# A change to a kernel

A Trainium2 kernel in raw Bass. Each change is traced through the code before it is run; then its result is given, and at the end why.

## The inputs

From the reference program:

~~~python
kernel_name = 'mk_vit_tower_d1_tok_img768_r4_924ded'
~~~

The reference program's inputs, by name, type and shape:

~~~text
x: float32 [8, 3, 128, 128]
L0_tok_gamma: float32 [3840]
L0_tok_beta: float32 [3840]
L0_tok_W: float32 [3840, 192]
L0_tok_b: float32 [192]
L0_attn_W_in: float32 [902, 192]
L0_attn_conv_w: float32 [512, 1, 4]
L0_attn_conv_b: float32 [512]
L0_attn_dt_bias: float32 [6]
L0_attn_A_log: float32 [6]
L0_attn_D_param: float32 [6]
L0_attn_norm_w: float32 [384]
L0_attn_W_out: float32 [192, 384]
L0_ffn_Ws: float32 [192, 9]
L0_ffn_bs: float32 [9]
L0_ffn_W1: float32 [9, 192, 768]
L0_ffn_b1: float32 [9, 768]
L0_ffn_W2: float32 [9, 768, 192]
L0_ffn_b2: float32 [9, 192]
~~~

## The kernel

This version passes the check below. Parts that the changes do not touch are left out, as marked.

~~~python
import concourse.bass as bass
from concourse import mybir
from contextlib import ExitStack
FP32 = mybir.dt.float32
I32 = mybir.dt.int32
U32 = mybir.dt.uint32
ALU = mybir.AluOpType
ACT = mybir.ActivationFunctionType
AX = mybir.AxisListType
P = 128
TOKENS, D = 512, 192
TILES = TOKENS // P
IMGS, SEQ = 8, 64
HALF = (slice(0, TOKENS // 2), slice(TOKENS // 2, TOKENS))
PATCH, CH = 16, 3
SHIFTS = 5
FEATS = PATCH * PATCH * CH * SHIFTS
EXT = PATCH + 2
KT = 8
QUADS = 4
QW = P // QUADS
DH = D // 2
DI, DS, NH, HD = 384, 64, 6, 64
NC4 = (DI + 2 * DS) // P
TAPS = 4
XB = (0, 1, 2, 0)
YB = (3, 1, 2, 0)
NE, FF = 9, 768
NR = NE - 1
FC = FF // P
FG = FC // 2
KB = D - P
OVER = (TOKENS - 1) // P
SLOTS = NR + OVER
STEPS = TILES + NR
WARM = (4, 5, 3, 3)
EPS = 1e-5
C_ID, C_STRICT, C_CUM = 0, P, 2 * P
C_IOTA = C_CUM + SEQ
C_BEFORE = C_IOTA + 16
C_LANE = C_BEFORE + P
C_TOK = C_LANE + P
C_N = C_TOK + TILES + 1
V_GAMMA, V_BETA = 0, SHIFTS * KT
V_TOKB = 2 * SHIFTS * KT
V_CW = V_TOKB + D
V_CB = V_CW + NC4 * TAPS
V_DTB = V_CB + NC4
V_ALOG = V_DTB + NH
V_DPAR = V_ALOG + NH
V_NW = V_DPAR + NH
V_BS = V_NW + DI // P
V_MULT = V_BS + NE
V_N = V_MULT + KT
def vit_tower(nc, xT_d, wtok_d, const_d, vec_d, win_d, wout_d, ws_d, b2_d, w1a_d, w1b_d, w2_d, rows_d, base_d, out_d):
    ctx = ExitStack()
    with ctx:
        def sb(name, shape, dt=FP32):
            return ctx.enter_context(nc.sbuf_tensor(name, shape, dt))
        def sem(name):
            return ctx.enter_context(nc.semaphore(name))
        cst = sb("cst", [P, C_N])
        vec = sb("vec", [P, V_N])
        win = sb("win", [DH, 2, 2 * DI + 2 * DS + NH])
        wout = sb("wout", [P, DI // P, D])
        ws = sb("ws", [P, 2, QW])
        b2 = sb("b2", [NE, D])
        w1a = sb("w1a", [P, NE, FF])
        w1b = sb("w1b", [P, NE, FG, P])
        b1r = sb("b1r", [NE, FF])
# ... lines 71 to 74 left out
        ones = sb("ones", [P, P])
# ... lines 76 to 80 left out
        def view(*dims):
            n = 1
            for d in dims:
                n *= d
            a = arena[:, place[0]:place[0] + n]
            place[0] += n
            if len(dims) == 2:
                a = a.rearrange("p (a b) -> p a b", b=dims[1])
            if len(dims) == 3:
                a = a.rearrange("p (a b c) -> p a b c", b=dims[1], c=dims[2])
            return a
# ... lines 92 to 102 left out
        E = view(TILES, DI)
# ... lines 104 to 107 left out
        M = view(TILES, NH * P).rearrange("p t (h l) -> p t h l", l=P)
# ... lines 109 to 112 left out
        y_s = view(4, D)
        hb = view(4, D + 1)
        pos1 = view(TILES, P)
        coefT = view(TOKENS)[0:NE]
        h = sb("h", [P, TILES, D + 2])
        u = sb("u", [P, TILES, D])
        uT = sb("uT", [P, 2, TOKENS])
# ... lines 120 to 134 left out
        lg = sb("lg", [P, TILES, NE])
        ex = sb("ex", [P, TILES, NE])
        oh = sb("oh", [P, TILES, NE])
        coef = sb("coef", [P, TILES, NE])
        m4 = sb("m4", [P, TILES])
        p4 = sb("p4", [P, TILES])
        gate_first = sb("gate_first", [P, TILES])
        cnt = sb("cnt", [P, 2, TILES, NR])
        tot = sb("tot", [P, NR])
        more = sb("more", [P, NR, OVER])
        need = sb("need", [P, NR])
        end = sb("end", [P, NR])
        shift = sb("shift", [P, NR])
        rank = sb("rank", [P, 2, TILES])
        slot = sb("slot", [P, TILES])
        slot_u = sb("slot_u", [P, TILES], U32)
        slot_hi = sb("slot_hi", [P, TILES], I32)
        slot_lo = sb("slot_lo", [P, TILES], I32)
        f_hi = sb("f_hi", [P, TILES])
        f_lo = sb("f_lo", [P, TILES])
        tile1 = sb("tile1", [P, TILES, SLOTS])
        tok_u = sb("tok_u", [P, SLOTS], U32)
        tok_w = sb("tok_w", [P, SLOTS], U32)
        tok_f = sb("tok_f", [P, SLOTS])
# ... lines 159 to 162 left out
        ps = ctx.enter_context(nc.psum_tensor("ps", [P, 8, 512], FP32))
        ident = cst[:, C_ID:C_ID + P]
        strict = cst[:, C_STRICT:C_STRICT + P]
        cum = cst[:, C_CUM:C_CUM + SEQ]
        iota = cst[:, C_IOTA:C_IOTA + NE]
        before = cst[:, C_BEFORE:C_BEFORE + P]
# ... lines 169 to 175 left out
        router_loaded = sem("router_loaded")
# ... lines 177 to 238 left out
        u2T_ready = [sem(f"u2T_ready{i}") for i in range(2)]
        u2T_doubled = sem("u2T_doubled")
        logits_ready = sem("logits_ready")
        logits_less_max = sem("logits_less_max")
        exp_ready = sem("exp_ready")
        choice_ready = sem("choice_ready")
        shares_ready = sem("shares_ready")
        shares_turned = sem("shares_turned")
        coefT_ready = sem("coefT_ready")
        ranks_ready = sem("ranks_ready")
        slots_ready = sem("slots_ready")
        slot_tokens_ready = sem("slot_tokens_ready")
        indices_ready = sem("indices_ready")
        overflow_known = sem("overflow_known")
        rows_stored = sem("rows_stored")
        base_stored = sem("base_stored")
        out_stored = sem("out_stored")
# ... lines 256 to 264 left out
        down_ready = sem("down_ready")
        result_ready = sem("result_ready")
        biases_ready = sem("biases_ready")
        biases_added = sem("biases_added")
        dve_done = sem("dve_done")
        act_done = sem("act_done")
        def expert(j):
            return j + 1 if j < NR else 0
        def l1_bank(j, f):
            return 2 * ((j + 1) % 2) + f % 2
        def l1_cols(f):
            return slice(f // 2 * P, (f // 2 + 1) * P)
# ... lines 277 to 280 left out
        def _(sp):
            sp.dma_start(vec[:], vec_d).then_inc(vec_loaded, 16)
            for t in range(KT):
                sp.dma_start(wtok[:, t], wtok_d[t]).then_inc(wtok_loaded[t], 16)
            sp.dma_start(win[:], win_d).then_inc(win_loaded, 16)
            sp.dma_start(wout[:], wout_d).then_inc(wout_loaded, 16)
            sp.dma_start(ws[:], ws_d).then_inc(router_loaded, 16)
            sp.dma_start(b2[:], b2_d).then_inc(router_loaded, 16)
            sp.dma_start(b1r[:], w1b_d[:, KB]).then_inc(b1_loaded, 16)
            for e in range(NE):
                sp.dma_start(w1a[:, e], w1a_d[e]).then_inc(expert_loaded[e], 16)
                for half in range(2):
                    sp.dma_start(w1b[half * KB:(half + 1) * KB, e],
                                 low_rows(w1b_d[e, 0:KB])[half]).then_inc(expert_loaded[e], 16)
                sp.dma_start(w2[:, e], w2_d[e]).then_inc(expert_loaded[e], 16)
            sp.wait_ge(u2_ready, TILES)
            sp.dma_start(rows_d.rearrange("(i p) d -> p i d", p=P), u[:]).then_inc(rows_stored, 16)
            sp.wait_ge(result_ready, TILES)
            sp.dma_start(base_d.rearrange("(i p) d -> p i d", p=P), h[:, :, 0:D + 1]).then_inc(base_stored, 16)
            sp.dma_start(out_d.rearrange("(i p) d -> p i d", p=P), h[:, :, 0:D]).then_inc(out_stored, 16)
            sp.wait_ge(overflow_known, 1)
            spare = sp.value_load(who_i[0:1, OVER:OVER + 1], min_val=0, max_val=OVER)
            for o in range(OVER):
                with sp.If(spare < OVER - o):
                    e = sp.value_load(who_i[0:1, o:o + 1], min_val=1, max_val=NR)
                    sp.wait_ge(down_ready, STEPS + o if o else TILES)
                    sp.dma_start(w1a[:, 0], w1a_d[bass.ds(e, 1)]).then_inc(overflow_loaded, 16)
                    for half in range(2):
                        low = w1b_d[bass.ds(e, 1), 0:KB].rearrange("o k f -> (o k) f")
                        sp.dma_start(w1b[half * KB:(half + 1) * KB, 0], low_rows(low)[half]).then_inc(overflow_loaded, 16)
                    sp.dma_start(w2[:, 0], w2_d[bass.ds(e, 1)]).then_inc(overflow_loaded, 16)
            sp.wait_ge(out_stored, 16)
        @block.gpsimd
        def _(pool):
            pool.memset(ones[:], 1.0).then_inc(ones_set, 1)
            pool.memset(eps[:], EPS).then_inc(eps_set, 1)
            pool.memset(mean[:], 1.0 / QW).then_inc(mean_set, 1)
            for t in range(1, KT):
                pool.wait_ge(squares_ready, t + 1)
                if t > 1:
                    pool.wait_ge(squares_added, t - 1)
                first = xT2[:, 0] if t == 1 else partx[:]
                pool.tensor_tensor(partx[:], first, xT2[:, t], ALU.add).then_inc(squares_added, 1)
            pool.wait_ge(vec_loaded, 16)
            pool.wait_ge(wout_loaded, 16)
# ... lines 326 to 356 left out
            def gather(j):
                if j >= NR:
                    pool.wait_ge(rows_turned, j - NR + 1)
                pool.indirect_dma_start(xg[:, j % NR], None, rows_d,
                                        bass.IndirectOffsetOnAxis(ap=tok_u[:, j:j + 1], axis=0)
                                        ).then_inc(rows_gathered[j % NR], 16)
            def gather_base(j):
                if j >= 4:
                    pool.wait_ge(result_ready, TILES + j - 3)
                pool.indirect_dma_start(hb[:, j % 4], None, base_d,
                                        bass.IndirectOffsetOnAxis(ap=tok_u[:, j:j + 1], axis=0)
                                        ).then_inc(base_gathered[j % 4], 16)
            def scatter(j):
                pool.wait_ge(result_ready, TILES + j + 1)
                pool.indirect_dma_start(out_d, bass.IndirectOffsetOnAxis(ap=tok_w[:, j:j + 1], axis=0),
                                        y_s[:, j % 4], None, bounds_check=TOKENS - 1, oob_is_err=False
                                        ).then_inc(scattered[j % 4], 16)
            pool.wait_ge(rows_stored, 16)
            pool.wait_ge(indices_ready, 1)
            for j in range(NR):
                gather(j)
            pool.wait_ge(base_stored, 16)
            for j in range(4):
                gather_base(j)
            pool.wait_ge(out_stored, 16)
            for j in range(NR):
                scatter(j)
                if j + 4 < NR:
                    gather_base(j + 4)
            pool.wait_ge(overflow_known, 1)
            spare = pool.value_load(who_i[0:1, OVER:OVER + 1], min_val=0, max_val=OVER)
            for o in range(OVER):
                with pool.If(spare < OVER - o):
# ... lines 390 to 397 left out
        def _(act):
            done = [0]
            def link(ins):
                done[0] += 1
                ins.then_inc(act_done, 1)
                act.wait_ge(act_done, done[0])
# ... lines 404 to 508 left out
            def hidden0(f):
                act.wait_ge(hidden0_ready, f // 2 + 1)
                act.activation(hT0[:, f], ps[:, f % 4], ACT.Gelu, bias=b1[:, 0, f:f + 1]).then_inc(gelu0_ready, 1)
            def hidden(j, bias):
                act.wait_ge(hidden_ready, j + 1)
                if j >= 2:
                    act.wait_ge(down_ready, TILES + j - 1)
                for f in range(FC):
                    last = act.activation(hT[:, j % 2, f * P:(f + 1) * P], ps[:, l1_bank(j, f), l1_cols(f)], ACT.Gelu,
                                          bias=bias[:, f:f + 1])
                last.then_inc(gelu_ready, 1)
            act.wait_ge(b1_ready, 1)
            for f in range(FC):
                hidden0(f)
                if f == 3:
                    act.wait_ge(shares_turned, 1)
                    act.activation(coefT[:], ps[0:NE, 6], ACT.Copy).then_inc(coefT_ready, 1)
            for j in range(NR):
                hidden(j, b1[:, j + 1])
            spare = act.value_load(who_i[0:1, OVER:OVER + 1], min_val=0, max_val=OVER)
# ... lines 529 to 537 left out
        def _(dve):
            done = [0]
            def link(ins):
                done[0] += 1
                ins.then_inc(dve_done, 1)
                dve.wait_ge(dve_done, done[0])
# ... lines 544 to 687 left out
            for half, bank in enumerate((5, 7)):
                dve.wait_ge(u2_turned, half + 1)
                dve.tensor_copy(uT[0:KB, 1, HALF[half]], ps[0:KB, bank, HALF[0]]).then_inc(u2T_ready[half], 1)
            dve.wait_ge(logits_ready, 1)
            logit_rows = ps[:, 7, 0:P].rearrange("p (t e) -> p t e", e=QW)[:, :, 0:NE]
            bsb = vec[:, V_BS:V_BS + NE].unsqueeze(1).to_broadcast([P, TILES, NE])
            iob = iota.unsqueeze(1).to_broadcast([P, TILES, NE])
            def wide(a):
                return a.unsqueeze(2).to_broadcast([P, TILES, NE])
            link(dve.tensor_tensor(lg[:], logit_rows, bsb, ALU.add))
            link(dve.tensor_reduce(m4[:], lg[:], AX.X, ALU.max))
            dve.tensor_tensor(lg[:], lg[:], wide(m4[:]), ALU.subtract).then_inc(logits_less_max, 1)
            dve.wait_ge(logits_less_max, 1)
            link(dve.tensor_scalar(oh[:], lg[:], 0.0, -float(NE), ALU.is_equal, ALU.mult))
            link(dve.tensor_tensor(oh[:], oh[:], iob, ALU.add))
            link(dve.tensor_reduce(m4[:], oh[:], AX.X, ALU.min))
            link(dve.tensor_scalar(m4[:], m4[:], float(NE), None, ALU.add))
            dve.tensor_tensor(oh[:], iob, wide(m4[:]), ALU.is_equal).then_inc(choice_ready, 1)
            dve.wait_ge(exp_ready, 1)
            link(dve.tensor_reduce(s4[:], ex[:], AX.X, ALU.add))
            link(dve.reciprocal(p4[:], s4[:]))
            link(dve.tensor_tensor(coef[:], oh[:], wide(p4[:]), ALU.mult))
            link(dve.tensor_scalar(s4[:], p4[:], -1.0, 1.0, ALU.mult, ALU.add))
            dve.tensor_tensor(coef[:, :, 0], coef[:, :, 0], s4[:], ALU.add).then_inc(shares_ready, 1)
            link(dve.tensor_tensor(gate_first[:], p4[:], oh[:, :, 0], ALU.mult))
            link(dve.tensor_tensor(h[:, :, D], p4[:], gate_first[:], ALU.subtract))
            dve.wait_ge(ranks_ready, 1)
            link(dve.tensor_copy(cnt[:], ps[:, 7, 0:2 * TILES * NR].rearrange("p (a t e) -> p a t e", a=2, e=NR)))
            link(dve.tensor_reduce(tot[:], cnt[:, 1].rearrange("p t e -> p e t"), AX.X, ALU.add))
            totb = tot[:].unsqueeze(2).to_broadcast([P, NR, OVER])
            full = iota[:, 1:OVER + 1].unsqueeze(1).to_broadcast([P, NR, OVER])
            link(dve.tensor_scalar(tot[:], tot[:], 1.0 / P, None, ALU.mult))
            link(dve.tensor_tensor(more[:], totb, full, ALU.is_gt))
            link(dve.tensor_reduce(need[:], more[:], AX.X, ALU.add))
            link(dve.tensor_tensor_scan(end[:], ones[:, 0:NR], need[:], 0.0, ALU.mult, ALU.add))
            link(dve.tensor_tensor(shift[:], end[:], need[:], ALU.subtract))
            link(dve.tensor_tensor(shift[:], shift[:], iota[:, 0:NR], ALU.subtract))
            link(dve.tensor_scalar(shift[:], shift[:], float(P), float(P * (NR - 1)), ALU.mult, ALU.add))
            for i in range(1, TILES):
                link(dve.tensor_tensor(cnt[:, 1, i], cnt[:, 1, i - 1], cnt[:, 1, i], ALU.add))
            link(dve.tensor_tensor(cnt[:, 0, 1:], cnt[:, 0, 1:], cnt[:, 1, :TILES - 1], ALU.add))
            link(dve.tensor_tensor(cnt[:, 0], cnt[:, 0], oh[:, :, 1:NE], ALU.mult))
            shiftb = shift[:].unsqueeze(1).to_broadcast([P, TILES, NR])
            link(dve.tensor_tensor(cnt[:, 1], shiftb, oh[:, :, 1:NE], ALU.mult))
            link(dve.tensor_reduce(rank[:], cnt[:], AX.X, ALU.add))
            link(dve.scalar_tensor_tensor(slot[:], rank[:, 0], float(P), rank[:, 1], ALU.is_ge, ALU.mult))
            link(dve.tensor_tensor(slot[:], slot[:], rank[:, 0], ALU.add))
            link(dve.scalar_tensor_tensor(slot[:], m4[:], float(P), slot[:], ALU.mult, ALU.add))
            link(dve.tensor_scalar(slot[:], slot[:], -float(P), 0.0, ALU.add, ALU.max))
            link(dve.tensor_copy(slot_u[:], slot[:]))
            link(dve.tensor_scalar(slot_hi[:], slot_u[:].bitcast(I32), 7, None, ALU.arith_shift_right))
            link(dve.tensor_scalar(slot_lo[:], slot_u[:].bitcast(I32), P - 1, None, ALU.bitwise_and))
            link(dve.tensor_copy(f_lo[:], slot_lo[:]))
            link(dve.scalar_tensor_tensor(f_hi[:], oh[:, :, 0], float(SLOTS + 1), slot_hi[:], ALU.mult, ALU.add))
            io_s = cst[:, C_IOTA:C_IOTA + SLOTS].unsqueeze(1).to_broadcast([P, TILES, SLOTS])
            link(dve.tensor_tensor(tile1[:], io_s, f_hi[:].unsqueeze(2).to_broadcast([P, TILES, SLOTS]), ALU.is_equal))
            for i in range(TILES):
                link(dve.tensor_scalar(tile1[:, i], tile1[:, i], cst[:, C_TOK + i:C_TOK + i + 1], None, ALU.mult))
            for i in range(TILES):
                dve.tensor_scalar(pos1[:, i], cst[:, C_LANE:C_LANE + P], f_lo[:, i:i + 1], None,
                                  ALU.is_equal).then_inc(slots_ready, 1)
            def first_result(i):
                dve.wait_ge(down_ready, i + 1)
                dve.wait_ge(biases_added, i + 1)
                dve.scalar_tensor_tensor(h[:, i, 0:D], ps[:, 4 + i % 2, 0:D], coef[:, i, 0:1], h[:, i, 0:D],
                                         ALU.mult, ALU.add).then_inc(result_ready, 1)
            def last_biases(n):
                dve.wait_ge(biases_ready, n + 1)
                for i in (2 * n, 2 * n + 1):
                    dve.tensor_tensor(h[:, i, 0:D], h[:, i, 0:D], ps[:, 6, i % 2 * 256:i % 2 * 256 + D],
                                      ALU.add).then_inc(biases_added, 1)
            last_biases(0)
            first_result(0)
            dve.wait_ge(slot_tokens_ready, 1)
            tok1 = ps[:, 7, 128:128 + SLOTS]
            link(dve.tensor_scalar(tok_f[:], tok1, 0.0, cst[:, C_TOK + TILES:C_TOK + TILES + 1],
                                   ALU.is_equal, ALU.mult))
            link(dve.tensor_scalar(tok_u[:], tok1, -1.0, 0.0, ALU.add, ALU.max))
            link(dve.scalar_tensor_tensor(tok_f[:], tok1, -1.0, tok_f[:], ALU.add, ALU.add))
            dve.tensor_copy(tok_w[:], tok_f[:]).then_inc(indices_ready, 1)
            io_n = cst[:, C_IOTA:C_IOTA + OVER].unsqueeze(2).to_broadcast([P, OVER, NR])
            link(dve.tensor_tensor(past[:], io_n, end[:].unsqueeze(1).to_broadcast([P, OVER, NR]), ALU.is_ge))
            link(dve.tensor_reduce(who[:], past[:], AX.X, ALU.add))
            link(dve.tensor_scalar(who_i[:, 0:OVER], who[:], 1.0, float(NR), ALU.add, ALU.min))
            dve.tensor_scalar(who_i[:, OVER:OVER + 1], end[:, NR - 1:NR], -1.0, float(OVER),
                              ALU.mult, ALU.add).then_inc(overflow_known, 1)
            def gathered(j):
                dve.wait_ge(rows_turned, j + 1)
                if j >= 2:
                    dve.wait_ge(hidden_ready, j - 1)
                dve.tensor_copy(xr[:, j % 2, 0], ps[:, 6 + j % 2, 0:P]).then_inc(rowsT_ready, 1)
                for half in range(2):
                    dve.tensor_copy(xr[half * KB:(half + 1) * KB, j % 2, 1],
                                    ps[0:KB, 6 + j % 2, P:2 * P]).then_inc(rowsT_ready, 1)
            def result(j):
                dve.wait_ge(down_ready, TILES + j + 1)
                if j >= 4:
                    dve.wait_ge(scattered[j % 4], 16 * (j // 4))
                b = hb[:, j % 4]
                dve.wait_ge(base_gathered[j % 4], 16 * (j // 4 + 1))
                dve.scalar_tensor_tensor(y_s[:, j % 4], ps[:, 4 + j % 2, 0:D], b[:, D:D + 1], b[:, 0:D],
                                         ALU.mult, ALU.add).then_inc(result_ready, 1)
            last_biases(1)
            first_result(1)
            first_result(2)
            gathered(0)
            gathered(1)
            first_result(3)
            for j in range(NR):
                if j + 2 < NR:
                    gathered(j + 2)
                result(j)
            spare = dve.value_load(who_i[0:1, OVER:OVER + 1], min_val=0, max_val=OVER)
            for o in range(OVER):
                with dve.If(spare < OVER - o):
                    gathered(NR + o)
                    result(NR + o)
        @block.tensor
        def _(pe):
# ... lines 807 to 831 left out
            def keep_warm(n, bank):
                for _ in range(n):
                    mm(ps[:, bank], mean[:], ones[:, 0:1].to_broadcast([P, TOKENS]), start=True, stop=True)
# ... lines 835 to 862 left out
            def turn(produced, parts, banks, turned):
                for i in range(TILES):
                    pe.wait_ge(produced, i + 1)
                    for k, cols in enumerate(parts):
                        last = pe.transpose(ps[0:cols.stop - cols.start, banks[i // 2][k], i % 2 * P:(i % 2 + 1) * P],
                                            u[:, i, cols], ident)
                    if i % 2:
                        last.then_inc(turned, 1)
# ... lines 871 to 936 left out
            def out_projection(i):
                pe.wait_ge(yT_ready, i + 1)
                for c in range(DI // P):
                    last = mm(ps[:, YB[i], 0:D], yzT[:, i, c * P:(c + 1) * P], wout[:, c],
                              start=(c == 0), stop=(c == DI // P - 1))
                last.then_inc(out_projected, 1)
# ... lines 943 to 947 left out
            out_projection(3)
            keep_warm(WARM[3], 6)
            turn(u2_ready, (slice(0, P), slice(P, D)), ((4, 5), (6, 7)), u2_turned)
            pe.wait_ge(u2T_ready[0], 2)
            pe.wait_ge(u2T_ready[1], 2)
            pe.wait_ge(router_loaded, 32)
            for i in range(TILES):
                for k, rows in enumerate((slice(0, P), slice(0, KB))):
                    last = mm(ps[:, 7, i * QW:i * QW + NE], uT[rows, k, i * P:(i + 1) * P], ws[rows, k, 0:NE],
                              start=(k == 0), stop=(k == 1))
            last.then_inc(logits_ready, 1)
            def turn_rows(j):
                pe.wait_ge(rows_gathered[j % NR], 16 * (j // NR + 1))
                if j >= 2:
                    pe.wait_ge(rowsT_ready, 3 * (j - 1))
                b = 6 + j % 2
                pe.transpose(ps[:, b, 0:P], xg[:, j % NR, 0:P], ident)
                pe.transpose(ps[0:KB, b, P:2 * P], xg[:, j % NR, P:D], ident).then_inc(rows_turned, 1)
            def hidden0(g):
                if g == 0:
                    pe.wait_ge(expert_loaded[0], 64)
                    pe.wait_ge(u2T_doubled, 2)
                if g == 2:
                    pe.wait_ge(gelu0_ready, 2)
                for f in (2 * g, 2 * g + 1):
                    mm(ps[:, f % 4], w1a[:, 0, f * P:(f + 1) * P], uT[:, 0], start=True, stop=False)
                for half in range(2):
                    r = slice(half * KB, (half + 1) * KB)
                    last = mm(ps[:, (2 * g + half) % 4], w1b[r, 0, g], uT[r, 1], start=False, stop=True,
                              tile_position=(half * KB, 0))
                last.then_inc(hidden0_ready, 1)
            def down0(i):
                if i == 0:
                    pe.wait_ge(gelu0_ready, FC)
                if i >= 2:
                    pe.wait_ge(result_ready, i - 1)
                for f in range(FC):
                    last = mm(ps[:, 4 + i % 2, 0:D], hT0[:, f, i * P:(i + 1) * P], w2[:, 0, f],
                              start=(f == 0), stop=(f == FC - 1))
                last.then_inc(down_ready, 1)
            def hidden(j):
                pe.wait_ge(rowsT_ready, 3 * (j + 1))
                if j < 2:
                    pe.wait_ge(gelu0_ready, 2 * j + 4)
                else:
                    pe.wait_ge(gelu_ready, j - 1)
                if j < NR:
                    pe.wait_ge(expert_loaded[j + 1], 64)
                e = expert(j)
                for f in range(FC):
                    mm(ps[:, l1_bank(j, f), l1_cols(f)], w1a[:, e, f * P:(f + 1) * P], xr[:, j % 2, 0],
                       start=(f < 2), stop=False, skip_group_check=True)
                for f in range(FC):
                    r = slice(f % 2 * KB, (f % 2 + 1) * KB)
                    last = mm(ps[:, l1_bank(j, f), l1_cols(f)], w1b[r, e, f // 2], xr[r, j % 2, 1],
                              start=False, stop=True, skip_group_check=True, tile_position=(f % 2 * KB, 0))
                last.then_inc(hidden_ready, 1)
            def down(j):
                pe.wait_ge(gelu_ready, j + 1)
                pe.wait_ge(result_ready, TILES + j - 1)
                for f in range(FC):
                    last = mm(ps[:, 4 + j % 2, 0:D], hT[:, j % 2, f * P:(f + 1) * P], w2[:, expert(j), f],
                              start=(f == 0), stop=(f == FC - 1))
                last.then_inc(down_ready, 1)
            hidden0(0)
            pe.wait_ge(choice_ready, 1)
            mm(ps[:, 7, 0:TILES * NR], before, oh[:, :, 1:NE], start=True, stop=True)
            mm(ps[:, 7, TILES * NR:2 * TILES * NR], ones[:], oh[:, :, 1:NE],
               start=True, stop=True).then_inc(ranks_ready, 1)
            hidden0(1)
            pe.wait_ge(shares_ready, 1)
            for i in range(TILES):
                last = pe.transpose(ps[0:NE, 6, i * P:(i + 1) * P], coef[:, i], ident)
            last.then_inc(shares_turned, 1)
            hidden0(2)
            def last_biases(n):
                for i in (2 * n, 2 * n + 1):
                    last = mm(ps[:, 6, i % 2 * 256:i % 2 * 256 + D], coefT[:, i * P:(i + 1) * P], b2[:],
                              start=True, stop=True)
                last.then_inc(biases_ready, 1)
            pe.wait_ge(coefT_ready, 1)
            last_biases(0)
            down0(0)
            down0(1)
            pe.wait_ge(slots_ready, TILES)
            for i in range(TILES):
                last = mm(ps[:, 7, 128:128 + SLOTS], pos1[:, i], tile1[:, i], start=(i == 0), stop=(i == TILES - 1))
            last.then_inc(slot_tokens_ready, 1)
            pe.wait_ge(biases_added, 2)
            last_biases(1)
            down0(2)
            down0(3)
            pe.wait_ge(biases_added, TILES)
            turn_rows(0)
            pe.wait_ge(indices_ready, 1)
            turn_rows(1)
            for j in range(NR):
                hidden(j)
                if j + 2 < NR:
                    turn_rows(j + 2)
                if j:
                    down(j - 1)
            down(NR - 1)
            pe.wait_ge(overflow_known, 1)
            spare = pe.value_load(who_i[0:1, OVER:OVER + 1], min_val=0, max_val=OVER)
            for o in range(OVER):
                with pe.If(spare < OVER - o):
# ... lines 1055 to 1058 left out
def kernel(**inputs):
# ... lines 1060 to 1083 left out
    def rows(v):
        return np.broadcast_to(v.reshape(1, -1), (P, v.size))
# ... lines 1086 to 1091 left out
    vec = np.concatenate([gamma, beta, rows(a["L0_tok_b"]),
                          cols(a["L0_attn_conv_w"].reshape(-1, TAPS)), cols(a["L0_attn_conv_b"]),
                          rows(a["L0_attn_dt_bias"]), rows(a["L0_attn_A_log"]), rows(a["L0_attn_D_param"]),
                          cols(a["L0_attn_norm_w"]), rows(a["L0_ffn_bs"]), wrap(seen.reshape(-1))], 1)
# ... lines 1096 to 1100 left out
    ws = np.zeros((2, P, QW), np.float32)
    ws.reshape(2 * P, QW)[:D, :NE] = a["L0_ffn_Ws"]
    ws = ws.transpose(1, 0, 2)
# ... lines 1104 to 1117 left out
    for name, v in data.items():
        arrays[name + "_dram"] = np.ascontiguousarray(v)
        args.append(nc.dram_tensor(name + "_dram", v.shape, mybir.dt.from_np(v.dtype), kind="ExternalInput").ap())
    args.append(nc.dram_tensor("expert_rows", (TOKENS, D), FP32, kind="Internal").ap())
    args.append(nc.dram_tensor("token_base", (TOKENS, D + 1), FP32, kind="Internal").ap())
    args.append(nc.dram_tensor("out", (TOKENS, D), FP32, kind="ExternalOutput").ap())
# ... lines 1124 to 1127 left out
~~~

## The check

Each version is built for the chip and then run in the instruction-level simulator with its race detector on. The run must end, and the outputs must be finite and agree with the reference within bounds. A version can fail by a data race, a semaphore race, a deadlock, NaN or inf, wrong values, a read of memory that it has not written, or a refusal by the build. The simulator fills memory that was never written with NaN and refuses most reads of bytes that still belong to an earlier tile. The race detector takes semaphore waits and drains, with what follows from them, as order. Queue order serves between TensorE's matmuls and transposes, except in the row-tile case below; on another engine it does not order a compute instruction's write after an earlier compute instruction's read, whatever the distance. It also counts as data races, when nothing orders them, two engines on one PSUM bank and 32-partition quadrant, reads included; two matmuls from different row tiles of one tiling mode into one bank and quadrant; and two Pool instructions in which different Q7 cores both read or both write the same 16 partitions, the cores being counted from each operand's start partition. A wait on an engine's compute instruction covers its earlier compute instructions. Most reads of SBUF or PSUM bytes last written under another tensor's name are refused, padding included.

## Change 1, to the kernel above

~~~diff
--- before.py
+++ after.py
@@ -25,6 +25,7 @@
 TAPS = 4
 XB = (0, 1, 2, 0)
 YB = (3, 1, 2, 0)
+BB = (6, 7, 4, 5)
 NE, FF = 9, 768
 NR = NE - 1
 FC = FF // P
@@ -64,7 +65,7 @@
         win = sb("win", [DH, 2, 2 * DI + 2 * DS + NH])
         wout = sb("wout", [P, DI // P, D])
         ws = sb("ws", [P, 2, QW])
-        b2 = sb("b2", [NE, D])
+        b2 = sb("b2", [P, D])
         w1a = sb("w1a", [P, NE, FF])
         w1b = sb("w1b", [P, NE, FG, P])
         b1r = sb("b1r", [NE, FF])
@@ -113,7 +114,7 @@
         y_s = view(4, D)
         hb = view(4, D + 1)
         pos1 = view(TILES, P)
-        coefT = view(TOKENS)[0:NE]
+        coefT = view(P)
         h = sb("h", [P, TILES, D + 2])
         u = sb("u", [P, TILES, D])
         uT = sb("uT", [P, 2, TOKENS])
@@ -135,24 +136,26 @@
         lg = sb("lg", [P, TILES, NE])
         ex = sb("ex", [P, TILES, NE])
         oh = sb("oh", [P, TILES, NE])
-        coef = sb("coef", [P, TILES, NE])
+        coef = sb("coef", [P, TILES, QW])
         m4 = sb("m4", [P, TILES])
+        first = sb("first", [P, TILES])
         p4 = sb("p4", [P, TILES])
         gate_first = sb("gate_first", [P, TILES])
-        cnt = sb("cnt", [P, 2, TILES, NR])
+        cnt = sb("cnt", [P, TILES, NR])
         tot = sb("tot", [P, NR])
         more = sb("more", [P, NR, OVER])
         need = sb("need", [P, NR])
         end = sb("end", [P, NR])
         shift = sb("shift", [P, NR])
-        rank = sb("rank", [P, 2, TILES])
-        slot = sb("slot", [P, TILES])
-        slot_u = sb("slot_u", [P, TILES], U32)
-        slot_hi = sb("slot_hi", [P, TILES], I32)
-        slot_lo = sb("slot_lo", [P, TILES], I32)
-        f_hi = sb("f_hi", [P, TILES])
+        shifts4 = sb("shifts4", [P, TILES, NR])
+        rank = sb("rank", [P, TILES])
+        place4 = sb("place4", [P, TILES])
+        rank_u = sb("rank_u", [P, TILES], U32)
+        rank_hi = sb("rank_hi", [P, TILES], I32)
+        rank_lo = sb("rank_lo", [P, TILES], I32)
         f_lo = sb("f_lo", [P, TILES])
-        tile1 = sb("tile1", [P, TILES, SLOTS])
+        tile1 = sb("tile1", [P, TILES, NR])
+        tile2 = sb("tile2", [P, TILES, OVER])
         tok_u = sb("tok_u", [P, SLOTS], U32)
         tok_w = sb("tok_w", [P, SLOTS], U32)
         tok_f = sb("tok_f", [P, SLOTS])
@@ -246,9 +249,14 @@
         shares_turned = sem("shares_turned")
         coefT_ready = sem("coefT_ready")
         ranks_ready = sem("ranks_ready")
+        shares_blanked = sem("shares_blanked")
         slots_ready = sem("slots_ready")
         slot_tokens_ready = sem("slot_tokens_ready")
         indices_ready = sem("indices_ready")
+        targets_ready = sem("targets_ready")
+        spare_slots_ready = sem("spare_slots_ready")
+        spare_tokens_ready = sem("spare_tokens_ready")
+        spare_targets_ready = sem("spare_targets_ready")
         overflow_known = sem("overflow_known")
         rows_stored = sem("rows_stored")
         base_stored = sem("base_stored")
@@ -285,7 +293,8 @@
             sp.dma_start(win[:], win_d).then_inc(win_loaded, 16)
             sp.dma_start(wout[:], wout_d).then_inc(wout_loaded, 16)
             sp.dma_start(ws[:], ws_d).then_inc(router_loaded, 16)
-            sp.dma_start(b2[:], b2_d).then_inc(router_loaded, 16)
+            for q in range(QUADS):
+                sp.dma_start(b2[q * QW:q * QW + NE], b2_d).then_inc(router_loaded, 16)
             sp.dma_start(b1r[:], w1b_d[:, KB]).then_inc(b1_loaded, 16)
             for e in range(NE):
                 sp.dma_start(w1a[:, e], w1a_d[e]).then_inc(expert_loaded[e], 16)
@@ -295,8 +304,10 @@
                 sp.dma_start(w2[:, e], w2_d[e]).then_inc(expert_loaded[e], 16)
             sp.wait_ge(u2_ready, TILES)
             sp.dma_start(rows_d.rearrange("(i p) d -> p i d", p=P), u[:]).then_inc(rows_stored, 16)
-            sp.wait_ge(result_ready, TILES)
-            sp.dma_start(base_d.rearrange("(i p) d -> p i d", p=P), h[:, :, 0:D + 1]).then_inc(base_stored, 16)
+            for i in range(TILES):
+                sp.wait_ge(result_ready, i + 1)
+                sp.dma_start(base_d[i * P:(i + 1) * P], h[:, i, 0:D + 1]).then_inc(base_stored, 16)
+            sp.wait_ge(base_stored, 16 * TILES)
             sp.dma_start(out_d.rearrange("(i p) d -> p i d", p=P), h[:, :, 0:D]).then_inc(out_stored, 16)
             sp.wait_ge(overflow_known, 1)
             spare = sp.value_load(who_i[0:1, OVER:OVER + 1], min_val=0, max_val=OVER)
@@ -314,6 +325,7 @@
         def _(pool):
             pool.memset(ones[:], 1.0).then_inc(ones_set, 1)
             pool.memset(eps[:], EPS).then_inc(eps_set, 1)
+            pool.memset(coef[:], 0.0).then_inc(shares_blanked, 1)
             pool.memset(mean[:], 1.0 / QW).then_inc(mean_set, 1)
             for t in range(1, KT):
                 pool.wait_ge(squares_ready, t + 1)
@@ -375,14 +387,16 @@
             pool.wait_ge(indices_ready, 1)
             for j in range(NR):
                 gather(j)
-            pool.wait_ge(base_stored, 16)
+            pool.wait_ge(base_stored, 16 * TILES)
             for j in range(4):
                 gather_base(j)
             pool.wait_ge(out_stored, 16)
+            pool.wait_ge(targets_ready, 1)
             for j in range(NR):
                 scatter(j)
                 if j + 4 < NR:
                     gather_base(j + 4)
+            pool.wait_ge(spare_targets_ready, 1)
             pool.wait_ge(overflow_known, 1)
             spare = pool.value_load(who_i[0:1, OVER:OVER + 1], min_val=0, max_val=OVER)
             for o in range(OVER):
@@ -522,7 +536,7 @@
                 hidden0(f)
                 if f == 3:
                     act.wait_ge(shares_turned, 1)
-                    act.activation(coefT[:], ps[0:NE, 6], ACT.Copy).then_inc(coefT_ready, 1)
+                    act.activation(coefT[:], ps[:, 6, 0:P], ACT.Copy).then_inc(coefT_ready, 1)
             for j in range(NR):
                 hidden(j, b1[:, j + 1])
             spare = act.value_load(who_i[0:1, OVER:OVER + 1], min_val=0, max_val=OVER)
@@ -689,88 +703,83 @@
                 dve.wait_ge(u2_turned, half + 1)
                 dve.tensor_copy(uT[0:KB, 1, HALF[half]], ps[0:KB, bank, HALF[0]]).then_inc(u2T_ready[half], 1)
             dve.wait_ge(logits_ready, 1)
-            logit_rows = ps[:, 7, 0:P].rearrange("p (t e) -> p t e", e=QW)[:, :, 0:NE]
-            bsb = vec[:, V_BS:V_BS + NE].unsqueeze(1).to_broadcast([P, TILES, NE])
+            logit_rows = ps[:, 4, 0:P].rearrange("p (t e) -> p t e", e=QW)[:, :, 0:NE]
             iob = iota.unsqueeze(1).to_broadcast([P, TILES, NE])
             def wide(a):
                 return a.unsqueeze(2).to_broadcast([P, TILES, NE])
-            link(dve.tensor_tensor(lg[:], logit_rows, bsb, ALU.add))
-            link(dve.tensor_reduce(m4[:], lg[:], AX.X, ALU.max))
-            dve.tensor_tensor(lg[:], lg[:], wide(m4[:]), ALU.subtract).then_inc(logits_less_max, 1)
-            dve.wait_ge(logits_less_max, 1)
-            link(dve.tensor_scalar(oh[:], lg[:], 0.0, -float(NE), ALU.is_equal, ALU.mult))
-            link(dve.tensor_tensor(oh[:], oh[:], iob, ALU.add))
-            link(dve.tensor_reduce(m4[:], oh[:], AX.X, ALU.min))
-            link(dve.tensor_scalar(m4[:], m4[:], float(NE), None, ALU.add))
-            dve.tensor_tensor(oh[:], iob, wide(m4[:]), ALU.is_equal).then_inc(choice_ready, 1)
+            slot_lanes = cst[:, C_LANE:C_LANE + P]
+            tokens = cst[:, C_TOK:C_TOK + TILES]
+            tot_rows = ps[:, 5, TILES * NR:(TILES + 1) * NR]
+            def wide_r(a):
+                return a.unsqueeze(2).to_broadcast([P, TILES, NR])
+            link(dve.tensor_reduce(m4[:], logit_rows, AX.X, ALU.max))
+            link(dve.tensor_tensor(oh[:], logit_rows, wide(m4[:]), ALU.is_equal))
+            link(dve.scalar_tensor_tensor(oh[:], oh[:], -float(NE), iob, ALU.mult, ALU.add))
+            link(dve.tensor_reduce(first[:], oh[:], AX.X, ALU.min))
+            dve.scalar_tensor_tensor(oh[:], iob, -float(NE), wide(first[:]), ALU.add, ALU.is_equal).then_inc(choice_ready, 1)
+            dve.tensor_tensor(lg[:], logit_rows, wide(m4[:]), ALU.subtract).then_inc(logits_less_max, 1)
+            dve.wait_ge(choice_ready, 1)
+            dve.tensor_tensor(tile1[:], oh[:, :, 1:NE], wide_r(tokens), ALU.mult).then_inc(slots_ready, 1)
+            dve.wait_ge(ranks_ready, 1)
+            link(dve.tensor_tensor(cnt[:], ps[:, 5, 0:TILES * NR].rearrange("p (t e) -> p t e", e=NR), oh[:, :, 1:NE], ALU.mult))
+            link(dve.tensor_reduce(rank[:], cnt[:], AX.X, ALU.add))
+            for i in range(TILES):
+                dve.tensor_scalar(pos1[:, i], slot_lanes, rank[:, i:i + 1], None, ALU.is_equal).then_inc(slots_ready, 1)
             dve.wait_ge(exp_ready, 1)
+            dve.wait_ge(shares_blanked, 1)
             link(dve.tensor_reduce(s4[:], ex[:], AX.X, ALU.add))
             link(dve.reciprocal(p4[:], s4[:]))
-            link(dve.tensor_tensor(coef[:], oh[:], wide(p4[:]), ALU.mult))
+            link(dve.tensor_tensor(coef[:, :, 0:NE], oh[:], wide(p4[:]), ALU.mult))
             link(dve.tensor_scalar(s4[:], p4[:], -1.0, 1.0, ALU.mult, ALU.add))
             dve.tensor_tensor(coef[:, :, 0], coef[:, :, 0], s4[:], ALU.add).then_inc(shares_ready, 1)
+            tok1 = ps[:, 7, 128:128 + NR]
+            dve.wait_ge(slot_tokens_ready, 1)
+            dve.tensor_scalar(tok_u[:, 0:NR], tok1, -1.0, 0.0, ALU.add, ALU.max).then_inc(indices_ready, 1)
+            def targets(n, tok, ready):
+                link(dve.tensor_scalar(tok_f[:, n], tok, 0.0, cst[:, C_TOK + TILES:C_TOK + TILES + 1],
+                                       ALU.is_equal, ALU.mult))
+                link(dve.scalar_tensor_tensor(tok_f[:, n], tok, -1.0, tok_f[:, n], ALU.add, ALU.add))
+                dve.tensor_copy(tok_w[:, n], tok_f[:, n]).then_inc(ready, 1)
+            targets(slice(0, NR), tok1, targets_ready)
             link(dve.tensor_tensor(gate_first[:], p4[:], oh[:, :, 0], ALU.mult))
             link(dve.tensor_tensor(h[:, :, D], p4[:], gate_first[:], ALU.subtract))
-            dve.wait_ge(ranks_ready, 1)
-            link(dve.tensor_copy(cnt[:], ps[:, 7, 0:2 * TILES * NR].rearrange("p (a t e) -> p a t e", a=2, e=NR)))
-            link(dve.tensor_reduce(tot[:], cnt[:, 1].rearrange("p t e -> p e t"), AX.X, ALU.add))
+            link(dve.tensor_scalar(tot[:], tot_rows, 1.0 / P, None, ALU.mult))
             totb = tot[:].unsqueeze(2).to_broadcast([P, NR, OVER])
             full = iota[:, 1:OVER + 1].unsqueeze(1).to_broadcast([P, NR, OVER])
-            link(dve.tensor_scalar(tot[:], tot[:], 1.0 / P, None, ALU.mult))
             link(dve.tensor_tensor(more[:], totb, full, ALU.is_gt))
             link(dve.tensor_reduce(need[:], more[:], AX.X, ALU.add))
             link(dve.tensor_tensor_scan(end[:], ones[:, 0:NR], need[:], 0.0, ALU.mult, ALU.add))
-            link(dve.tensor_tensor(shift[:], end[:], need[:], ALU.subtract))
-            link(dve.tensor_tensor(shift[:], shift[:], iota[:, 0:NR], ALU.subtract))
-            link(dve.tensor_scalar(shift[:], shift[:], float(P), float(P * (NR - 1)), ALU.mult, ALU.add))
-            for i in range(1, TILES):
-                link(dve.tensor_tensor(cnt[:, 1, i], cnt[:, 1, i - 1], cnt[:, 1, i], ALU.add))
-            link(dve.tensor_tensor(cnt[:, 0, 1:], cnt[:, 0, 1:], cnt[:, 1, :TILES - 1], ALU.add))
-            link(dve.tensor_tensor(cnt[:, 0], cnt[:, 0], oh[:, :, 1:NE], ALU.mult))
-            shiftb = shift[:].unsqueeze(1).to_broadcast([P, TILES, NR])
-            link(dve.tensor_tensor(cnt[:, 1], shiftb, oh[:, :, 1:NE], ALU.mult))
-            link(dve.tensor_reduce(rank[:], cnt[:], AX.X, ALU.add))
-            link(dve.scalar_tensor_tensor(slot[:], rank[:, 0], float(P), rank[:, 1], ALU.is_ge, ALU.mult))
-            link(dve.tensor_tensor(slot[:], slot[:], rank[:, 0], ALU.add))
-            link(dve.scalar_tensor_tensor(slot[:], m4[:], float(P), slot[:], ALU.mult, ALU.add))
-            link(dve.tensor_scalar(slot[:], slot[:], -float(P), 0.0, ALU.add, ALU.max))
-            link(dve.tensor_copy(slot_u[:], slot[:]))
-            link(dve.tensor_scalar(slot_hi[:], slot_u[:].bitcast(I32), 7, None, ALU.arith_shift_right))
-            link(dve.tensor_scalar(slot_lo[:], slot_u[:].bitcast(I32), P - 1, None, ALU.bitwise_and))
-            link(dve.tensor_copy(f_lo[:], slot_lo[:]))
-            link(dve.scalar_tensor_tensor(f_hi[:], oh[:, :, 0], float(SLOTS + 1), slot_hi[:], ALU.mult, ALU.add))
-            io_s = cst[:, C_IOTA:C_IOTA + SLOTS].unsqueeze(1).to_broadcast([P, TILES, SLOTS])
-            link(dve.tensor_tensor(tile1[:], io_s, f_hi[:].unsqueeze(2).to_broadcast([P, TILES, SLOTS]), ALU.is_equal))
-            for i in range(TILES):
-                link(dve.tensor_scalar(tile1[:, i], tile1[:, i], cst[:, C_TOK + i:C_TOK + i + 1], None, ALU.mult))
-            for i in range(TILES):
-                dve.tensor_scalar(pos1[:, i], cst[:, C_LANE:C_LANE + P], f_lo[:, i:i + 1], None,
-                                  ALU.is_equal).then_inc(slots_ready, 1)
-            def first_result(i):
-                dve.wait_ge(down_ready, i + 1)
-                dve.wait_ge(biases_added, i + 1)
-                dve.scalar_tensor_tensor(h[:, i, 0:D], ps[:, 4 + i % 2, 0:D], coef[:, i, 0:1], h[:, i, 0:D],
-                                         ALU.mult, ALU.add).then_inc(result_ready, 1)
-            def last_biases(n):
-                dve.wait_ge(biases_ready, n + 1)
-                for i in (2 * n, 2 * n + 1):
-                    dve.tensor_tensor(h[:, i, 0:D], h[:, i, 0:D], ps[:, 6, i % 2 * 256:i % 2 * 256 + D],
-                                      ALU.add).then_inc(biases_added, 1)
-            last_biases(0)
-            first_result(0)
-            dve.wait_ge(slot_tokens_ready, 1)
-            tok1 = ps[:, 7, 128:128 + SLOTS]
-            link(dve.tensor_scalar(tok_f[:], tok1, 0.0, cst[:, C_TOK + TILES:C_TOK + TILES + 1],
-                                   ALU.is_equal, ALU.mult))
-            link(dve.tensor_scalar(tok_u[:], tok1, -1.0, 0.0, ALU.add, ALU.max))
-            link(dve.scalar_tensor_tensor(tok_f[:], tok1, -1.0, tok_f[:], ALU.add, ALU.add))
-            dve.tensor_copy(tok_w[:], tok_f[:]).then_inc(indices_ready, 1)
             io_n = cst[:, C_IOTA:C_IOTA + OVER].unsqueeze(2).to_broadcast([P, OVER, NR])
             link(dve.tensor_tensor(past[:], io_n, end[:].unsqueeze(1).to_broadcast([P, OVER, NR]), ALU.is_ge))
             link(dve.tensor_reduce(who[:], past[:], AX.X, ALU.add))
             link(dve.tensor_scalar(who_i[:, 0:OVER], who[:], 1.0, float(NR), ALU.add, ALU.min))
             dve.tensor_scalar(who_i[:, OVER:OVER + 1], end[:, NR - 1:NR], -1.0, float(OVER),
                               ALU.mult, ALU.add).then_inc(overflow_known, 1)
+            def spare_slots():
+                link(dve.tensor_tensor(shift[:], end[:], need[:], ALU.subtract))
+                shiftb = shift[:].unsqueeze(1).to_broadcast([P, TILES, NR])
+                link(dve.tensor_tensor(shifts4[:], shiftb, oh[:, :, 1:NE], ALU.mult))
+                link(dve.tensor_reduce(place4[:], shifts4[:], AX.X, ALU.add))
+                link(dve.tensor_copy(rank_u[:], rank[:]))
+                link(dve.tensor_scalar(rank_hi[:], rank_u[:].bitcast(I32), 7, None, ALU.arith_shift_right))
+                link(dve.tensor_scalar(rank_lo[:], rank_u[:].bitcast(I32), P - 1, None, ALU.bitwise_and))
+                link(dve.tensor_copy(f_lo[:], rank_lo[:]))
+                link(dve.tensor_tensor(place4[:], place4[:], rank_hi[:], ALU.add))
+                link(dve.scalar_tensor_tensor(place4[:], rank[:], float(P), place4[:], ALU.is_ge, ALU.mult))
+                io_s = iota[:, 1:OVER + 1].unsqueeze(1).to_broadcast([P, TILES, OVER])
+                link(dve.tensor_tensor(tile2[:], io_s, place4[:].unsqueeze(2).to_broadcast([P, TILES, OVER]), ALU.is_equal))
+                link(dve.tensor_tensor(tile2[:], tile2[:], tokens.unsqueeze(2).to_broadcast([P, TILES, OVER]), ALU.mult))
+                for i in range(TILES):
+                    dve.tensor_scalar(pos1[:, i], slot_lanes, f_lo[:, i:i + 1], None, ALU.is_equal).then_inc(spare_slots_ready, 1)
+            def first_result(i):
+                dve.wait_ge(down_ready, i + 1)
+                dve.wait_ge(biases_added, i + 1)
+                dve.scalar_tensor_tensor(h[:, i, 0:D], ps[:, 4 + i % 2, 0:D], coef[:, i, 0:1], h[:, i, 0:D],
+                                         ALU.mult, ALU.add).then_inc(result_ready, 1)
+            dve.wait_ge(biases_ready, 1)
+            for i in range(TILES):
+                dve.tensor_tensor(h[:, i, 0:D], h[:, i, 0:D], ps[:, BB[i], 256:256 + D],
+                                  ALU.add).then_inc(biases_added, 1)
             def gathered(j):
                 dve.wait_ge(rows_turned, j + 1)
                 if j >= 2:
@@ -787,16 +796,21 @@
                 dve.wait_ge(base_gathered[j % 4], 16 * (j // 4 + 1))
                 dve.scalar_tensor_tensor(y_s[:, j % 4], ps[:, 4 + j % 2, 0:D], b[:, D:D + 1], b[:, 0:D],
                                          ALU.mult, ALU.add).then_inc(result_ready, 1)
-            last_biases(1)
+            first_result(0)
             first_result(1)
+            gathered(0)
             first_result(2)
-            gathered(0)
             gathered(1)
             first_result(3)
+            spare_slots()
             for j in range(NR):
                 if j + 2 < NR:
                     gathered(j + 2)
                 result(j)
+            dve.wait_ge(spare_tokens_ready, 1)
+            tok2 = ps[:, 7, 448:448 + OVER]
+            link(dve.tensor_scalar(tok_u[:, NR:SLOTS], tok2, -1.0, 0.0, ALU.add, ALU.max))
+            targets(slice(NR, SLOTS), tok2, spare_targets_ready)
             spare = dve.value_load(who_i[0:1, OVER:OVER + 1], min_val=0, max_val=OVER)
             for o in range(OVER):
                 with dve.If(spare < OVER - o):
@@ -948,13 +962,16 @@
             out_projection(3)
             keep_warm(WARM[3], 6)
             turn(u2_ready, (slice(0, P), slice(P, D)), ((4, 5), (6, 7)), u2_turned)
+            pe.wait_ge(router_loaded, 16 * (1 + QUADS))
             pe.wait_ge(u2T_ready[0], 2)
-            pe.wait_ge(u2T_ready[1], 2)
-            pe.wait_ge(router_loaded, 32)
-            for i in range(TILES):
+            logit_rows = ps[:, 4, 0:P].rearrange("p (t e) -> p t e", e=QW)[:, :, 0:NE]
+            mm(logit_rows, ones[0:1], vec[0:1, V_BS:V_BS + NE].unsqueeze(1).to_broadcast([1, TILES, NE]),
+               start=True, stop=False, skip_group_check=True)
+            for i in range(TILES):
+                pe.wait_ge(u2T_ready[i // 2], 2)
                 for k, rows in enumerate((slice(0, P), slice(0, KB))):
-                    last = mm(ps[:, 7, i * QW:i * QW + NE], uT[rows, k, i * P:(i + 1) * P], ws[rows, k, 0:NE],
-                              start=(k == 0), stop=(k == 1))
+                    last = mm(ps[:, 4, i * QW:i * QW + NE], uT[rows, k, i * P:(i + 1) * P], ws[rows, k, 0:NE],
+                              start=False, stop=(k == 1), skip_group_check=True)
             last.then_inc(logits_ready, 1)
             def turn_rows(j):
                 pe.wait_ge(rows_gathered[j % NR], 16 * (j // NR + 1))
@@ -963,14 +980,16 @@
                 b = 6 + j % 2
                 pe.transpose(ps[:, b, 0:P], xg[:, j % NR, 0:P], ident)
                 pe.transpose(ps[0:KB, b, P:2 * P], xg[:, j % NR, P:D], ident).then_inc(rows_turned, 1)
-            def hidden0(g):
+            def hidden0_high(g):
                 if g == 0:
                     pe.wait_ge(expert_loaded[0], 64)
-                    pe.wait_ge(u2T_doubled, 2)
+                    pe.wait_ge(u2T_ready[1], 2)
                 if g == 2:
                     pe.wait_ge(gelu0_ready, 2)
                 for f in (2 * g, 2 * g + 1):
                     mm(ps[:, f % 4], w1a[:, 0, f * P:(f + 1) * P], uT[:, 0], start=True, stop=False)
+            def hidden0_low(g):
+                pe.wait_ge(u2T_doubled, 2)
                 for half in range(2):
                     r = slice(half * KB, (half + 1) * KB)
                     last = mm(ps[:, (2 * g + half) % 4], w1b[r, 0, g], uT[r, 1], start=False, stop=True,
@@ -979,6 +998,7 @@
             def down0(i):
                 if i == 0:
                     pe.wait_ge(gelu0_ready, FC)
+                    pe.wait_ge(biases_added, TILES)
                 if i >= 2:
                     pe.wait_ge(result_ready, i - 1)
                 for f in range(FC):
@@ -1009,37 +1029,37 @@
                     last = mm(ps[:, 4 + j % 2, 0:D], hT[:, j % 2, f * P:(f + 1) * P], w2[:, expert(j), f],
                               start=(f == 0), stop=(f == FC - 1))
                 last.then_inc(down_ready, 1)
-            hidden0(0)
+            hidden0_high(0)
+            hidden0_low(0)
             pe.wait_ge(choice_ready, 1)
-            mm(ps[:, 7, 0:TILES * NR], before, oh[:, :, 1:NE], start=True, stop=True)
-            mm(ps[:, 7, TILES * NR:2 * TILES * NR], ones[:], oh[:, :, 1:NE],
-               start=True, stop=True).then_inc(ranks_ready, 1)
-            hidden0(1)
+            chosen = oh[:, :, 1:NE]
+            ranks = ps[:, 5, 0:TILES * NR].rearrange("p (t e) -> p t e", e=NR)
+            mm(ranks, before, chosen, start=True, stop=False, skip_group_check=True)
+            for i in range(1, TILES):
+                mm(ranks[:, i:], ones[:], chosen[:, 0:TILES - i], start=False, stop=(i == TILES - 1), skip_group_check=True)
+            for i in range(TILES):
+                last = mm(ps[:, 5, TILES * NR:(TILES + 1) * NR], ones[:], chosen[:, i], start=False, stop=(i == TILES - 1),
+                          skip_group_check=True)
+            last.then_inc(ranks_ready, 1)
+            hidden0_high(1)
+            for i in range(TILES):
+                pe.wait_ge(slots_ready, i + 2)
+                last = mm(ps[:, 7, 128:128 + NR], pos1[:, i], tile1[:, i], start=(i == 0), stop=(i == TILES - 1))
+            last.then_inc(slot_tokens_ready, 1)
+            hidden0_low(1)
             pe.wait_ge(shares_ready, 1)
-            for i in range(TILES):
-                last = pe.transpose(ps[0:NE, 6, i * P:(i + 1) * P], coef[:, i], ident)
-            last.then_inc(shares_turned, 1)
-            hidden0(2)
-            def last_biases(n):
-                for i in (2 * n, 2 * n + 1):
-                    last = mm(ps[:, 6, i % 2 * 256:i % 2 * 256 + D], coefT[:, i * P:(i + 1) * P], b2[:],
-                              start=True, stop=True)
-                last.then_inc(biases_ready, 1)
+            pe.transpose(ps[:, 6, 0:P], coef[:].rearrange("p t e -> p (t e)"), ident).then_inc(shares_turned, 1)
+            hidden0_high(2)
+            hidden0_low(2)
             pe.wait_ge(coefT_ready, 1)
-            last_biases(0)
-            down0(0)
-            down0(1)
-            pe.wait_ge(slots_ready, TILES)
-            for i in range(TILES):
-                last = mm(ps[:, 7, 128:128 + SLOTS], pos1[:, i], tile1[:, i], start=(i == 0), stop=(i == TILES - 1))
-            last.then_inc(slot_tokens_ready, 1)
-            pe.wait_ge(biases_added, 2)
-            last_biases(1)
-            down0(2)
-            down0(3)
-            pe.wait_ge(biases_added, TILES)
+            pe.wait_ge(targets_ready, 1)
+            for i in range(TILES):
+                q = slice(i * QW, i * QW + NE)
+                last = mm(ps[:, BB[i], 256:256 + D], coefT[q], b2[q], start=True, stop=True, tile_position=(i * QW, 0))
+            last.then_inc(biases_ready, 1)
+            for i in range(TILES):
+                down0(i)
             turn_rows(0)
-            pe.wait_ge(indices_ready, 1)
             turn_rows(1)
             for j in range(NR):
                 hidden(j)
@@ -1048,6 +1068,10 @@
                 if j:
                     down(j - 1)
             down(NR - 1)
+            for i in range(TILES):
+                pe.wait_ge(spare_slots_ready, i + 1)
+                last = mm(ps[:, 7, 448:448 + OVER], pos1[:, i], tile2[:, i], start=(i == 0), stop=(i == TILES - 1))
+            last.then_inc(spare_tokens_ready, 1)
             pe.wait_ge(overflow_known, 1)
             spare = pe.value_load(who_i[0:1, OVER:OVER + 1], min_val=0, max_val=OVER)
             for o in range(OVER):
~~~

### Trace

1. The diff, hunk by hunk.
- `BB = (6, 7, 4, 5)`: banks for the bias products.
- `b2` becomes [128, 192]; `coefT` becomes `view(P)` on all partitions; `coef` is [P, 4, 32]; `cnt`, `rank`, `tile1` shrink; `first`, `shifts4`, `place4`, `tile2` and the `rank_*` tensors are new.
- New semaphores: `shares_blanked`, `targets_ready`, `spare_slots_ready`, `spare_tokens_ready`, `spare_targets_ready`.
- SP: four `b2` loads, four `base_d` stores.
- Pool: memset of `coef`, new waits before the scatters.
- ACT: one [128, 128] copy out of bank 6.
- DVE: logits read from bank 4, ranks and totals from bank 5, tokens from bank 7 columns 128:136; the total chain moves after `targets(...)`; spare slots are computed later.
- PE: bias logits by matmul, prefix ranks by matmul, one share transpose, four bias matmuls on row tiles, spare tokens in bank 7 at 448.

2. Load counts. `router_loaded` gets 16 for `ws` and 4 × 16 for `b2`, 80 in all. PE waits for `16 * (1 + QUADS)` = 80, the full total. The four `base_d` stores give 64, and both SP and Pool wait for `16 * TILES` = 64. No wait asks for a partial count, so sharing a semaphore does no harm.

3. Are the logits formed properly in bank 4? `turn` puts half 0 in banks 4 and 5, half 1 in 6 and 7. PE waits for `u2T_ready[0]` at 2 before the bias matmul; the DVE increment on it follows its copy of bank 5. The other increment, for bank 4, stands in left-out lines. The matmul `ones[0:1]` by `vec[0:1, ...]` has K = 1 and writes columns 0:9, 32:41, 64:73, 96:105 with `start=True`. The eight following matmuls have `start=False` and hit just those columns, so they add. For i = 2 and 3 `u2T_ready[1]` is awaited. The load wait that covers `vec` for PE is in unseen lines, though `u2T_ready` follows DVE work far down the chain. Values hold.

4. Expert choice. `oh` becomes -9 × is_max + index, the minimum is index - 9 of the first maximum, and `iota - 9 == first` gives the one-hot. `lg` is then written and `logits_less_max` raised. The DVE waits on `choice_ready` before `oh` is read for `tile1`. This is the old result by another path.

5. Ranks in bank 5. `before` by `chosen` starts columns 0:32. For i = 1, `ranks[:, 1:]` gets ones × chosen[0:3]; i = 2 adds chosen[0:2] to tiles 2 and 3; i = 3 adds chosen[0] to tile 3. Tile 3 thus has 0, 1 and 2 added, the exclusive prefix. The totals at 32:40 have `start=False`: the first start cleared the bank's bits, so i = 0 overwrites and the next three add. The Trainium skill's page "PSUM — Partial Sum Buffer" states this per-bank clear and overwrite rule. Correct.

6. Slot tokens. `slots_ready` is 1 after `tile1` and 2..5 after `pos1[0..3]`. PE waits for `i + 2`: 2, 3, 4, 5. `rank` 0..127 meets a lane; larger ranks meet none and go to the spare path. `tok_u[:, 0:8]` is written before `indices_ready`. Could this cycle? DVE waits for `ranks_ready`, which precedes PE's `slots_ready` waits; `shares_ready` is raised before DVE waits for `slot_tokens_ready`; PE waits for `shares_ready` after raising `slot_tokens_ready`. No cycle.

7. Shares. Pool zeroes all of `coef`, DVE waits for `shares_blanked`, then fills columns 0:9. The transpose of [128, 128] puts tile i, expert e at partition 32i + e. ACT copies all 128 rows to `coefT`. The bias matmul reads `coefT[32i:32i+9]` and `b2[32i:32i+9]`, both written, starting at 0, 32, 64, 96 as `tile_position` says. The four row tiles write banks 6, 7, 4, 5, one each, so no two row tiles meet in one bank.

8. Do the four bias matmuls meet another engine in their banks?
- Bank 6: the last reader is ACT's copy; `pe.wait_ge(coefT_ready, 1)` orders it.
- Bank 7: `tok1` is read by `tok_u` and by the first and second ops of `targets`, all before `targets_ready`, which PE awaits.
- Bank 4: `logit_rows` is read last for `lg`, earlier on DVE than `targets_ready`. Ordered.
- Bank 5: readers are `cnt`, before `targets_ready`, and `link(dve.tensor_scalar(tot[:], tot_rows, 1.0 / P, None, ALU.mult))`, with `tot_rows = ps[:, 5, TILES * NR:(TILES + 1) * NR]`, columns 32:40.

9. Where does the `tot` read stand? The DVE order is `targets(slice(0, NR), tok1, targets_ready)`, `gate_first`, `h[:, :, D]`, then the `tot` read. The increment of `targets_ready` is on the `tok_w` copy, three instructions before it. On PE, after `pe.wait_ge(targets_ready, 1)`, i = 3 issues `mm(ps[:, BB[i], 256:256 + D], ...)` with bank 5, all four quadrants. Could another wait order them?
- `coefT_ready` comes from ACT after `shares_turned`, which needs `shares_ready`, raised earlier still.
- `hidden0_high(2)` waits for `gelu0_ready` 2, from ACT on hidden banks; `hidden0_low(2)` waits for `u2T_doubled`.
- In the other direction DVE's next wait on PE is `dve.wait_ge(biases_ready, 1)`, after the `tot` read.
- Later `overflow_known` is awaited by PE only at the tail.
So neither access is ordered before the other. The columns differ (32:40 against 256:448), but bank and quadrants are the same. The PSUM page of the Trainium skill says such a pair collides even on disjoint columns, so disjoint bytes do not save it. In time too they lie close: once `targets_ready` is raised PE may run the fourth matmul while DVE passes three linked ops.

10. Does the same happen elsewhere? `down0` waits for `biases_added` at 4, so banks 4 and 5 are free of the DVE reads by then, and `tot` is read too. `down0(2)` waits for `result_ready` 1, `down0(3)` for 2; DVE does `first_result(0)`, `first_result(1)` before `gathered(0)`, so `turn_rows(0)` is reachable. `turn_rows(0)` uses bank 6 after the biases are consumed.

11. Tail. `pos1` is rewritten in `spare_slots` after DVE saw `slot_tokens_ready`, so PE's reads are past. PE writes bank 7 at 448 after `hidden(7)`, whose wait `rowsT_ready` 24 covers DVE's read of bank 7. DVE waits for `spare_tokens_ready` before `tok2`; Pool waits for `spare_targets_ready`. `place4` = need prefix + rank >> 7, zero when rank < 128, compared with 1..3: the right spare index. These close.

12. Weighing. Values, counts and shapes hold on the printed lines. One fault stands: the DVE read of `tot_rows` in bank 5 and the fourth bias matmul into bank 5 have no wait between them in either direction. Since the detector judges by order rather than by luck of timing, it should report this on any schedule. The forecast is a data race by PSUM bank conflict.

Verdict before the run: it fails with a data race (chance of passing: 6 in 100).

### Result

The version failed with a data race.

~~~text
PsumBankConflict: PSUM bank conflict (core 0): PE WRITE(ps) and the earlier DVE READ(ps) both use PSUM bank 5, partitions 0-31, and nothing orders them: the earlier instruction is DVE instruction #158 and engine PE is only synchronized with DVE instructions through #155.
Prior Instruction I-1090 : DVE TensorScalarPtr wait:S[dve_done]>=70 out=[dt.float32@tot_set:[[8, 128], [1, 8]]] in=[dt.float32@ps_set+2592:[[4096, 128], [1, 8]], 0.0078125] op0=AluOpType.mult reverse0=False op1=AluOpType.bypass reverse1=False apply_transpose=False is_tensor_scalar_addr=False is_scalar_tensor_tensor=False is_tensor_tensor_scan=False negate_second_output=False  update:S[dve_done]++1
Current Instruction I-1631 :  PE Matmult out=[dt.float32@ps_set+2816:[[4096, 128], [1, 192]]] in=[dt.float32@b2_set+18432:[[192, 9], [1, 192]], dt.float32@arena_set+1716996:[[17800, 9], [1, 128]]] start_tensor_calc=True stop_tensor_calc=True tile_size=(32, 128) tile_position=(96, 0)  update:S[biases_ready]++1
~~~

## Trying a fix

Step 9 found it: DVE #158 is the linked `tot` read, PE's I-1631 the `tile_position=(96, 0)` bias matmul in bank 5, and #155 the `tok_w` copy raising `targets_ready`. The read must precede that increment; moving it ahead of `targets` needs no new semaphore.

~~~diff
--- before.py
+++ after.py
@@ -741,8 +741,8 @@
                 link(dve.scalar_tensor_tensor(tok_f[:, n], tok, -1.0, tok_f[:, n], ALU.add, ALU.add))
                 dve.tensor_copy(tok_w[:, n], tok_f[:, n]).then_inc(ready, 1)
+            link(dve.tensor_scalar(tot[:], tot_rows, 1.0 / P, None, ALU.mult))
             targets(slice(0, NR), tok1, targets_ready)
             link(dve.tensor_tensor(gate_first[:], p4[:], oh[:, :, 0], ALU.mult))
             link(dve.tensor_tensor(h[:, :, D], p4[:], gate_first[:], ALU.subtract))
-            link(dve.tensor_scalar(tot[:], tot_rows, 1.0 / P, None, ALU.mult))
             totb = tot[:].unsqueeze(2).to_broadcast([P, NR, OVER])
             full = iota[:, 1:OVER + 1].unsqueeze(1).to_broadcast([P, NR, OVER])
~~~

The `tot` read then follows `ranks_ready` and precedes `targets_ready`, which PE awaits before every bias matmul, so bank 5 is ordered. The number of `link` calls is unchanged, no storage is added, and no wait on PE moves, so no cycle appears. The remaining risk is a second fault that this one hid, in the spare slot tail or in a left-out line. The printed bank uses after the biases are all ordered, so a pass is likely. Chance of passing: 87 in 100.

The patched version passed the check.

The pass confirms that the `tot` read, now ahead of the `targets_ready` increment, is ordered before the fourth bias matmul, and that no other fault hid behind it for the check; the patched version was not run on a chip. The patch cures the fault and keeps every part of the change. Its one side effect is that `targets_ready` is raised one linked DVE instruction later. The printed lines show no other place to mend.

## Why change 1 failed

The deciding rule is in the message and in the Trainium skill's page "PSUM — Partial Sum Buffer": bank and quadrant count, not columns. The original kernel took `tot` from the SBUF copy `cnt`, and bank 5 received no bias product. On a chip, an overlap in time raises `PSUM_COLLISION` and can spoil `tot`, from which the overflow plan is made. Whether these two overlap there is timing, not run.

The trace in hindsight. The forecast before the first run was right, and by the real cause. Step 9 decided it, and the run confirmed it. Step 3 rested on left-out lines for the second `u2T_ready[0]` increment and for the wait that covers `vec`. The pass of the patched version, which keeps those lines, settles both doubts for the checker, along with the rank prefix, the slot waits, the row-tile biases and the tail. No second fault was named, and none showed.

To carry over. When a change sends matmul output to a PSUM bank that another engine also reads or writes, list every such access in the quadrants that the matmul writes. Check that waits, directly or through a chain, order each of them before or after the matmul, even when the columns differ. A semaphore raised before the last earlier read, as `targets_ready` was here, does not cover that read.
